# Shorter tail of the last expert: split final up-projection, tile-major closing down-projections, per-tile semaphores for the gathered sums

A Trainium2 kernel in raw Bass, reviewed for correctness before it was run.

## The reference

~~~python
import numpy as np
import jax
import jax.numpy as jnp
def _softmax(x, axis=-1):
    return jax.nn.softmax(x, axis=axis)
def _gelu(x):
    return jax.nn.gelu(x, approximate=True)
def _silu(x):
    return jax.nn.silu(x)
def _sigmoid(x):
    return jax.nn.sigmoid(x)
def _layernorm(x, axis=-1, eps=1e-05):
    m = jnp.mean(x, axis=axis, keepdims=True)
    v = jnp.var(x, axis=axis, keepdims=True)
    return (x - m) / jnp.sqrt(v + eps)
def _scatter_add(tgt, idx, src, axis=0):
    return tgt.at[idx].add(src)
def _segment_sum(src, seg, n):
    return jax.ops.segment_sum(src, seg, n)
kernel_name = 'mk_xattn_ffn_d1_seqx_r4_4ec89c'
def setup_inputs(seed: int=0):
    np.random.seed(seed)
    _w = jnp.asarray
    def _rec_inputs():
        import jax
        import jax.numpy as jnp
        _rk = jax.random.key(seed)
        x = 7.22e-05 + 1 * jax.random.normal(jax.random.fold_in(_rk, 1), (16, 128, 256), jnp.float32)
        _lenS = 128 - jax.random.randint(jax.random.fold_in(_rk, 7), (16,), 0, max(1, 128 // 4) + 1, jnp.int32)
        _lenS2 = 128 - jax.random.randint(jax.random.fold_in(_rk, 8), (16,), 0, max(1, 128 // 4) + 1, jnp.int32)
        _ctx_1024P = jax.random.normal(jax.random.fold_in(_rk, 11), (16, 16, 256), jnp.float32)
        _ctx_1024c = jax.random.dirichlet(jax.random.fold_in(_rk, 511), 0.3 * jnp.ones((16,), jnp.float32), (16, 128))
        _ctx_1024t = jnp.einsum('bsk,bkd->bsd', _ctx_1024c, _ctx_1024P)
        _ctx_1024t = _ctx_1024t * jax.lax.rsqrt(jnp.mean(jnp.square(_ctx_1024t)) + 1e-12) * 0.953939
        ctx_1024 = 0.00191187 + 0.999416 * (_ctx_1024t + 0.3 * jax.random.normal(jax.random.fold_in(_rk, 611), (16, 128, 256), jnp.float32))
        return (x, ctx_1024)
    x, ctx_1024 = _rec_inputs()
    def _L0_xattn_setup():
        import jax, jax.numpy as jnp
        import numpy as np
        EPS = 1e-06
        def _rmsnorm(x, w, eps=EPS):
            x32 = x.astype(jnp.float32)
            var = jnp.mean(x32 * x32, axis=-1, keepdims=True)
            return (x32 * jax.lax.rsqrt(var + eps)).astype(x.dtype) * w
        key = jax.random.key(seed)
        ks = jax.random.split(key, 6)
        B, S, K, H = (4, 512, 64, 256)
        return {'hidden_states': jax.random.normal(ks[0], (B, S, H), jnp.float32), 'memory_state': jax.random.normal(ks[1], (B, K, H), jnp.float32), 'q_w': jax.random.normal(ks[2], (H, H), jnp.float32) * (1.0 / np.sqrt(H)), 'k_w': jax.random.normal(ks[3], (H, H), jnp.float32) * (1.0 / np.sqrt(H)), 'norm_w': jnp.ones((H,), jnp.float32), 'gate_w': jax.random.normal(ks[4], (H, H), jnp.float32) * 0.02, 'gate_b': jnp.zeros((H,), jnp.float32)}
    _L0_xattn_all = _L0_xattn_setup()
    _L0_xattn_in = {k: v for k, v in _L0_xattn_all.items() if k in ('q_w', 'k_w', 'norm_w', 'gate_w', 'gate_b')}
    del _L0_xattn_all
    def _L0_ffn_setup():
        import jax, jax.numpy as jnp
        import numpy as np
        S, B, D, E, C, FF = (512, 4, 256, 8, 512, 1024)
        N = S * B
        key = jax.random.key(seed)
        ks = jax.random.split(key, 7)
        return {'hidden_states': jax.random.normal(ks[0], (S, B, D), dtype=jnp.float32), 'combine_weights': jax.random.uniform(ks[1], (N, E), dtype=jnp.float32), 'top_idx': jax.random.randint(ks[2], (C, E), 0, N, dtype=jnp.int64), 'W1': jax.random.normal(ks[3], (E, D, FF), dtype=jnp.float32) * (1.0 / np.sqrt(D)), 'b1': jnp.zeros((E, FF), dtype=jnp.float32), 'W2': jax.random.normal(ks[4], (E, FF, D), dtype=jnp.float32) * (1.0 / np.sqrt(FF)), 'b2': jnp.zeros((E, D), dtype=jnp.float32)}
    _L0_ffn_all = _L0_ffn_setup()
    _L0_ffn_in = {k: v for k, v in _L0_ffn_all.items() if k in ('combine_weights', 'top_idx', 'W1', 'b1', 'W2', 'b2')}
    del _L0_ffn_all
    return {'x': x, 'ctx_1024': ctx_1024, 'L0_xattn_q_w': _L0_xattn_in['q_w'], 'L0_xattn_k_w': _L0_xattn_in['k_w'], 'L0_xattn_norm_w': _L0_xattn_in['norm_w'], 'L0_xattn_gate_w': _L0_xattn_in['gate_w'], 'L0_xattn_gate_b': _L0_xattn_in['gate_b'], 'L0_ffn_combine_weights': _L0_ffn_in['combine_weights'], 'L0_ffn_top_idx': _L0_ffn_in['top_idx'], 'L0_ffn_W1': _L0_ffn_in['W1'], 'L0_ffn_b1': _L0_ffn_in['b1'], 'L0_ffn_W2': _L0_ffn_in['W2'], 'L0_ffn_b2': _L0_ffn_in['b2']}
def reference(x, ctx_1024, L0_xattn_q_w, L0_xattn_k_w, L0_xattn_norm_w, L0_xattn_gate_w, L0_xattn_gate_b, L0_ffn_combine_weights, L0_ffn_top_idx, L0_ffn_W1, L0_ffn_b1, L0_ffn_W2, L0_ffn_b2):
    import jax
    import jax.numpy as jnp
    def _L0_xattn_ref(hidden_states, memory_state, q_w, k_w, norm_w, gate_w, gate_b):
        import jax, jax.numpy as jnp
        import numpy as np
        EPS = 1e-06
        def _rmsnorm(x, w, eps=EPS):
            x32 = x.astype(jnp.float32)
            var = jnp.mean(x32 * x32, axis=-1, keepdims=True)
            return (x32 * jax.lax.rsqrt(var + eps)).astype(x.dtype) * w
        B, S, H = hidden_states.shape
        K = memory_state.shape[1]
        scale = 1.0 / np.sqrt(H)
        normed = _rmsnorm(hidden_states, norm_w)
        v_pool = jnp.concatenate([normed, memory_state], axis=1)
        q = jnp.einsum('bsh,oh->bso', normed, q_w)
        k = jnp.einsum('bth,oh->bto', v_pool, k_w)
        logits = jnp.einsum('bsd,btd->bst', q, k) * scale
        local = jnp.tril(jnp.ones((S, S), bool))
        mask = jnp.concatenate([local, jnp.ones((S, K), bool)], axis=1)
        logits = jnp.where(mask[None], logits, -jnp.inf)
        attn = jax.nn.softmax(logits, axis=-1)
        h_tilde = jnp.einsum('bst,bth->bsh', attn, v_pool)
        alpha = jax.nn.sigmoid(jnp.einsum('bsh,oh->bso', hidden_states, gate_w) + gate_b)
        return (1.0 - alpha) * hidden_states + alpha * h_tilde
    def _L0_ffn_ref(hidden_states, combine_weights, top_idx, W1, b1, W2, b2):
        import jax, jax.numpy as jnp
        import numpy as np
        S, B, D, E, C, FF = (512, 4, 256, 8, 512, 1024)
        N = S * B
        s, b, d = hidden_states.shape
        x = hidden_states.reshape(-1, d)
        tok = top_idx.T
        gathered = x[tok]
        h = jax.nn.gelu(jnp.einsum('ecd,edf->ecf', gathered, W1) + b1[:, None, :])
        out_e = jnp.einsum('ecf,efd->ecd', h, W2) + b2[:, None, :]
        e_ids = jnp.arange(tok.shape[0])[:, None]
        w = combine_weights[tok, e_ids]
        weighted = (out_e * w[..., None]).reshape(-1, d)
        out = jnp.zeros_like(x).at[tok.reshape(-1)].add(weighted)
        return out.reshape(s, b, d)
    x = x + _L0_xattn_ref(_layernorm(x, axis=-1), ctx_1024, L0_xattn_q_w, L0_xattn_k_w, L0_xattn_norm_w, L0_xattn_gate_w, L0_xattn_gate_b)
    x = x + _L0_ffn_ref(_layernorm(x, axis=-1), L0_ffn_combine_weights, L0_ffn_top_idx, L0_ffn_W1, L0_ffn_b1, L0_ffn_W2, L0_ffn_b2)
    return x
_drawn_inputs = setup_inputs
def setup_inputs(seed=0):
    import zlib
    import numpy as np
    out = dict(_drawn_inputs(seed))
    spreads = {'L0_xattn_norm_w': (1.0, 0.6),
     'L0_xattn_gate_b': (0.0, 0.47),
     'L0_ffn_b1': (0.0, 0.1),
     'L0_ffn_b2': (0.0, 0.1)}
    factors = {}
    for name, (base, spread) in spreads.items():
        noise = np.random.default_rng([zlib.crc32(name.encode()), seed]).standard_normal(out[name].shape)
        drawn = base * np.exp(spread * noise) if base else spread * noise
        out[name] = jnp.asarray(drawn.astype(out[name].dtype))
    for name, factor in factors.items():
        out[name] = (out[name] * factor).astype(out[name].dtype)
    return out
~~~

## The kernel before

This version passed the check below.

Parts that the change does not touch are left out, as marked.

~~~python
import concourse.bass as bass
from concourse import mybir
from contextlib import ExitStack
def build_xattn_moe(nc, x_in, ctx_in, q_w, k_w, norm_w, gate_w, gate_b, comb_w, top_idx, W1, b1, W2, b2, out):
    F32, F32R, BF16, I32, U32 = (mybir.dt.float32, mybir.dt.float32r, mybir.dt.bfloat16,
                                 mybir.dt.int32, mybir.dt.uint32)
    ALU, ACT = mybir.AluOpType, mybir.ActivationFunctionType
    ds = bass.ds
    P = 128
    NB, S, H = x_in.shape
    N = NB * S
    KH = H // P
    NPAIR = NB // 2
    SCALE = float(H) ** -0.5
    C, NE = top_idx.shape
    FF = W1.shape[2]
    NF = FF // P
    NT = C // P
    ROW = H + NE
    LN_EPS, RMS_EPS = 1e-5, 1e-6
    PIECE = 512
    W1C = KH * FF
    WC = W1C + NF * H
    X_GROUPS = ((0, 2), (2, 4), (4, 10), (10, NB))
    IDX_PARTS = 8
    NCH = 4
    CH = WC // NCH
    DUP = 1024.0
    SKIP = 4096.0
    MASKED = -1e30
    LAST = 7
    NG = 4
    assert NPAIR == LAST + 1 and NE == LAST + 1
    ctx = ExitStack()
    with ctx:
        def sb(name, shape, dt=F32):
            return ctx.enter_context(nc.sbuf_tensor(name, shape, dt))
        def sem(name):
            return ctx.enter_context(nc.semaphore(name))
        rows_dram = nc.dram_tensor("token_rows", [N, ROW], F32, kind="Internal").ap()
# ... lines 41 to 102 left out
        xg = x_all[:, 0:2 * NT * ROW].rearrange("p (s t r) -> p s t r", s=2, t=NT)
        accg = x_all[:, 2 * NT * ROW:2 * NT * ROW + NT * H].rearrange("p (t h) -> p t h", h=H)
        seen = normed[:, :, :, :].rearrange("p s b h -> p (s b h)").bitcast(BF16)\
            .rearrange("p (t c) -> p t c", t=NT)
        b2_bc = hn_cnat[:, :, :].rearrange("p a c -> p (a c)")
        g32 = keysT[:, :, :, :, :].rearrange("p s f k c -> p (s f) (k c)")
        g_hi = [g_hi_own[:, 0, :], g_hi_own[:, 1, :]] + [m[:, :, :].rearrange("p k h -> p (k h)") for m in (M_hi, M_lo)]
        g_lo = [g_lo_own[:, 0, :], g_lo_own[:, 1, :]] + [m[:, :, :].rearrange("p k h -> p (k h)")
                                                         for m in (gateT_hi, gateT_lo)]
        newrow = h[:, :, :, :].rearrange("p s b h -> p (s b) h")
        banks = [ctx.enter_context(nc.psum_tensor(f"bank{i}", [P, 512], F32)) for i in range(8)]
        ps_hnT = banks[0][:, :].rearrange("p (k b t) -> p k b t", k=KH, b=2)
        ps_cT = banks[1][:, :].rearrange("p (k b t) -> p k b t", k=KH, b=2)
        ps_q = banks[2][:, :].rearrange("p (k t) -> p k t", k=KH)
        ps_log = [banks[3][:, 0:2 * S], banks[4][:, 0:2 * S]]
        ps_gate = banks[5][:, :].rearrange("p (b t) -> p b t", b=2)
        ps_pT = banks[6][:, :].rearrange("p (b j s) -> p b j s", b=2, j=2)
        ps_pv = banks[7][:, :].rearrange("p (b t) -> p b t", b=2)
        ps_up = banks[0:2]
        ps_xT = banks[2:4]
        ps_down = [b[:, 0:H] for b in banks[4:8]]
        ps_xT0 = [[banks[2 + 4 * half + k][:, 0:C // 2] for k in range(KH)] for half in range(2)]
        x_in_s = [sem(f"x_loaded{g}") for g in range(4)]
        c_in_s = [sem(f"ctx_loaded{s}") for s in range(2)]
        wts_in = sem("qk_weights_loaded")
        gatew_in = sem("gate_weight_loaded")
        bc_in = sem("broadcasts_loaded")
        nwT_in = sem("norm_w_by_partition_loaded")
        bias_in = sem("bias_loaded")
        b2_in = sem("b2_loaded")
        idx_in = sem("idx_loaded")
        idxrows_in = sem("idx_rows_loaded")
        comb_in = sem("combine_copied")
        w_in = [sem(f"w_chunk_loaded{c}") for c in range(NCH)]
        consts = sem("pool_constants")
        ident_rdy = sem("ident_ready")
# ... lines 139 to 170 left out
        mix_rdy = sem("mixed_ready")
        xh_rdy = sem("x_plus_h_ready")
        x2_rdy = sem("x2_ready")
        st2 = sem("x2_stats")
        ve_rdy = sem("x2_var_eps_ready")
        rstd_rdy = sem("x2_rstd_ready")
        shift_rdy = sem("x2_shift_ready")
        xn_rdy = sem("xn2_ready")
        x2_out = [sem(f"x2_stored{s}") for s in range(2)]
        xn_out = [sem(f"xn2_stored{s}") for s in range(2)]
        whi_rdy = sem("w_hi_ready")
        wlo0_rdy = sem("expert0_w_lo_ready")
        wlo_rdy = sem("w_lo_ready")
        xg_in = [sem(f"rows_gathered{s}") for s in range(2)]
        first_rows_in = [sem(f"first_rows_gathered{t}") for t in range(NT)]
        acc_in = sem("sums_gathered")
        scat = sem("sums_scattered")
        xT_mm = sem("rows_transposed")
        xhi_rdy = sem("x_hi_ready")
        xlo_rdy = sem("x_lo_ready")
        up_mm = sem("up_product")
        g_rdy = sem("gelu_done")
        last_g_half = sem("last_gelu_first_half")
        last_glo_half = sem("last_g_lo_first_half")
        glo_rdy = sem("g_lo_ready")
        out_mm = sem("expert_output")
        accb_rdy = sem("bias_added_to_sums")
        new_rdy = sem("new_sums_ready")
        tot_rdy = sem("slot_totals")
        skip_rdy = sem("skip_ready")
        fac_rdy = sem("factor_ready")
        sidx_rdy = sem("scatter_idx_ready")
        waits_taken = sem("waits_taken")
        block = ctx.enter_context(nc.Block(no_gpsimd_drain=True))
        def take_waits(eng):
            eng.sem_inc(waits_taken, 1)
        def each_item(eng, body):
# ... lines 208 to 222 left out
        def steps_of(e):
            if is_first(e):
                return [(0, 0), (1, 0), (0, 1), (1, 1)] + [(f, None) for f in range(2, NF)]
            return [(f, None) for f in range(NF)]
        def steps_before(e):
            return 0 if is_first(e) else NF * e + 2
        def steps_until(e):
            return NF * e + NF + 2
        def side_work(e, j):
            if is_first(e):
                return {0: None, 1: 0, 2: None, 3: 1}.get(j, j - 2)
            return j
        def step_slots(half):
            return slice(0, C) if half is None else slice(half * C // 2, (half + 1) * C // 2)
        def step_tiles(half):
# ... lines 238 to 240 left out
        def is_first(item):
            return isinstance(item, int) and item == 0
        def is_last(item):
            return isinstance(item, int) and item == LAST
        def w_chunk(e, c):
# ... lines 246 to 253 left out
        def _(sp):
# ... lines 255 to 285 left out
            rows_v = rows_dram.rearrange("(b s) r -> s b r", s=S)
            def load_lists(part):
                n = C * NE // IDX_PARTS
                row_broadcast(idx_rows[:, part * n:(part + 1) * n],
                              top_idx.rearrange("c e -> (c e)")[part * n:(part + 1) * n]).then_inc(idxrows_in, 16)
            load_lists(0)
            load_lists(1)
# ... lines 293 to 322 left out
        def _(pool):
# ... lines 324 to 354 left out
            def attention(p, s, use):
# ... lines 356 to 361 left out
                if not is_last(p):
                    if not is_first(p):
                        pool.wait_ge(pv_mm, p)
                        take_waits(pool)
                    normed_rows(p + 1, 1 - s)
                if is_first(p):
# ... lines 368 to 378 left out
            pool.wait_ge(consts, 4)
            for t in range(NT - 1):
                seen_tile(t)
            rstd(LAST, 1)
            seen_tile(NT - 1)
            expert0_lo(LAST)
            idx = bass.IndirectOffsetOnAxis
            flat = out.rearrange("b s h -> (b s) h")
            def list_of(e, t):
                return idx(idx_all[:, t, e:e + 1].bitcast(U32), 0)
            def gather_rows(e, s):
                for t in range(NT):
                    g.indirect_dma_start(xg[:, s, t, :], None, rows_dram, list_of(e, t)).then_inc(xg_in[s], 16)
            def gather_sums(e):
                for t in range(NT):
                    g.indirect_dma_start(accg[:, t, :], None, flat, list_of(e, t)).then_inc(acc_in, 16)
            def scatter_sums(e):
                for t in range(NT):
                    pool.wait_ge(new_rdy, NT * e + t + 1)
                    take_waits(pool)
                    g.indirect_dma_start(flat, idx(sidx[:, t:t + 1].bitcast(U32), 0), newrow[:, t, :], None,
                                         bounds_check=N - 1, oob_is_err=False).then_inc(scat, 16)
            pool.wait_ge(comb_in, 16)
            for s in range(2):
                pool.wait_ge(xn_out[s], 16 * (NPAIR // 2) + 16 + 16 * s)
                pool.wait_ge(x2_out[s], 16 * (NPAIR // 2) + 16)
            pool.wait_ge(idx_in, 16)
            for t in range(NT):
                g.indirect_dma_start(xg[:, 0, t, :], None, rows_dram, list_of(0, t)).then_inc(first_rows_in[t], 16)
            gather_rows(1, 1)
            def expert(e, s):
                if e > 0:
                    scatter_sums(e - 1)
                    pool.wait_ge(scat, 16 * NT * e)
                    take_waits(pool)
                gather_sums(e)
                if e + 2 < NE:
                    pool.wait_ge(fac_rdy, e + 1)
                    take_waits(pool)
                    gather_rows(e + 2, s)
            for e in range(NE):
# ... lines 420 to 423 left out
        def _(act):
# ... lines 425 to 432 left out
            def hn_transposed(p, s):
                act.wait_ge(hnT_mm, p + 1)
                a.copy(hnT_hi[:, s, :, :], ps_hnT.rearrange("p k b t -> p k (b t)"))
            def query(p):
                act.wait_ge(q_mm, p + 1)
                a.copy(qT[:, :, :], ps_q).then_inc(q_ev, 1)
            def context_transposed(p, s):
                act.wait_ge(cT_mm, p + 1)
                a.copy(keysT[:, s, :, :, S:2 * S].rearrange("p b k t -> p k b t"), ps_cT).then_inc(cT_ev, 1)
            def M_high(m):
                act.wait_ge(setup_mm, m + 1)
                a.activation(M_hi[:, m, :], ps_log[m], ACT.Copy, scale=norm_wT[:, m:m + 1]).then_inc(setup_ev, 1)
            act.wait_ge(warm_rdy, 1)
            a.activation(rinv[:, :], junk[:, 0:2], ACT.Copy, scale=1.0)
            act.wait_ge(nwT_in, 16)
            M_high(0)
            hn_transposed(0, 0)
# ... lines 450 to 452 left out
            context_transposed(0, 0)
            act.wait_ge(setup_mm, 3)
            a.copy(gateT_hi[:, :, :], ps_gate).then_inc(setup_ev, 1)
            hn_transposed(1, 1)
            normed_transposed(1, 1)
            def normalised_x2(r, s, use):
                act.wait_ge(xn_out[s], 16 * use + 16)
                act.wait_ge(shift_rdy, r + 1)
                for b in range(2):
                    a.activation(xn2[:, s, b, :], x2[:, s, b, :], ACT.Identity, bias=shift2[:, s, b:b + 1],
                                 scale=rstd2[:, s, b:b + 1]).then_inc(xn_rdy, 1)
            def expert0_hi(p):
                col = ds(p * PIECE, PIECE)
                a.copy(w_hi[:, 0, col], w_raw[:, col]).then_inc(whi_rdy, 1)
            def attention(p, s, use):
                for b in range(2):
                    act.wait_ge(neg_rdy, 2 * p + b + 1)
                    a.activation(probs[:, b, :], probs[:, b, :], ACT.Exp, bias=neg_mx[:, b:b + 1], scale=SCALE,
                                 accum_out=rsum[:, b:b + 1]).then_inc(exp_rdy, 1)
                if has_second_next(p):
                    hn_transposed(p + 2, s)
                act.wait_ge(pT_mm, p + 1)
                a.copy(probsT, ps_pT).then_inc(pT_ev, 1)
                if has_second_next(p):
                    normed_transposed(p + 2, s)
                act.wait_ge(gate_rdy, 2 * p + 2)
                a.activation(gate_t, gate_t, ACT.Tanh, scale=0.5).then_inc(tanh_rdy, 1)
                if not is_last(p):
                    query(p + 1)
                    context_transposed(p + 1, 1 - s)
                if is_first(p):
                    for c in range(NCH):
                        act.wait_ge(w_in[c], 16)
                if not is_last(p):
                    expert0_hi(p)
                if not is_first(p):
                    normalised_x2(p - 1, 1 - s, use if s == 1 else use - 1)
            each_pair(act, attention)
            normalised_x2(LAST, 1, 3)
            expert0_hi(NPAIR - 1)
            act.wait_ge(setup_mm, 4)
            a.copy(biasT[:, :], banks[0][:, 0:NE * NF]).then_inc(setup_ev, 1)
            def x_hi_part(e, s):
                for k in range(KH):
                    act.wait_ge(xT_mm, x_parts_before(e) + k + 1)
                    a.copy(x_hi[:, s, k, :], ps_xT[k][:, :]).then_inc(xhi_rdy, 1)
            def first_x_hi(half):
                for k in range(KH):
                    act.wait_ge(xT_mm, KH * half + k + 1)
                    a.copy(x_hi[:, 0, k, step_slots(half)], ps_xT0[half][k]).then_inc(xhi_rdy, 1)
            a.activation(rinv[:, :], junk[:, 0:2], ACT.Gelu_apprx_tanh)
            first_x_hi(0)
            def expert(e, s, use):
                for j, (f, half) in enumerate(steps_of(e)):
                    c = step_slots(half)
                    act.wait_ge(up_mm, steps_before(e) + j + 1)
                    bias = biasT[:, ds(e * NF + f, 1)]
                    if is_last(e) and j == NF - 1:
                        for part in range(2):
                            c = step_slots(part)
                            a.activation(g32[:, f % NG, c], ps_up[j % 2][:, c], ACT.Gelu_apprx_tanh, bias=bias)
                            a.activation(g_hi[f % NG][:, c], ps_up[j % 2][:, c], ACT.Gelu_apprx_tanh, bias=bias)\
                                .then_inc(last_g_half if part == 0 else g_rdy, 1)
                        continue
                    a.activation(g32[:, f % NG, c], ps_up[j % 2][:, c], ACT.Gelu_apprx_tanh, bias=bias)
                    a.activation(g_hi[f % NG][:, c], ps_up[j % 2][:, c], ACT.Gelu_apprx_tanh, bias=bias)\
                        .then_inc(g_rdy, 1)
                    if is_first(e) and j == 1:
                        first_x_hi(1)
                    part = side_work(e, j)
                    if part is not None and not is_last(e):
                        if part % 2 == 0:
                            act.wait_ge(w_in[part // 2], 16 * e + 32)
                        col = slice(part * PIECE, (part + 1) * PIECE)
                        a.copy(w_hi[:, 1 - s, col], w_raw[:, col]).then_inc(whi_rdy, 1)
                        if part == 4:
                            x_hi_part(e + 1, 1 - s)
            each_item(act, expert)
        @block.vector
        def _(dve):
# ... lines 533 to 622 left out
            def aggr2(p, s):
                for b in range(2):
                    dve.wait_ge(st2, 4 * p + b + 1)
                    take_waits(dve)
                    v.bn_aggr(mv2[:, s, b, :], bn6b[:, b, :]).then_inc(st2, 1)
                dve.wait_ge(st2, 4 * p + 4)
                v.tensor_scalar(var_eps[:, s, :], mv2[:, s, :, 1], LN_EPS, None, ALU.add).then_inc(ve_rdy, 1)
            def shift(r, s):
                dve.wait_ge(rstd_rdy, r + 1)
                v.scalar_tensor_tensor(shift2[:, s, :], mv2[:, s, :, 0], -1.0, rstd2[:, s, :], ALU.mult, ALU.mult)\
                    .then_inc(shift_rdy, 1)
            def attention(p, s, use):
                last_use = use if s == 1 else use - 1
                if not is_first(p):
                    if has_second_next(p):
                        dve.wait_ge(n_rdy, p + 1)
                        take_waits(dve)
                        hn_rows(p + 2, s)
                    finish_diff(p - 1, 1 - s)
                    dve.wait_ge(pT_mm, p)
                for b in range(2):
                    dve.wait_ge(log_mm, 2 * p + b + 1)
                    take_waits(dve)
                    v.tensor_tensor_reduce(out=probs[:, b, :], in0=ps_log[b], in1=causal[:, :], scale=1.0,
                                           scalar=-3.0e38, op0=ALU.add, op1=ALU.max, accum_out=mx[:, b:b + 1])\
                        .then_inc(log_rdy, 1)
                for b in range(2):
                    dve.wait_ge(log_rdy, 2 * p + b + 1)
                    v.tensor_scalar(neg_mx[:, b:b + 1], mx[:, b:b + 1], -SCALE, None, ALU.mult).then_inc(neg_rdy, 1)
                if not is_first(p):
                    mix(p - 1)
# ... lines 654 to 709 left out
            for b in range(2):
                dve.wait_ge(last_steps, b + 3)
                x2_half = v.scalar_tensor_tensor(x2[:, last_s, b, :], diff[:, b, :], 0.5,
                                                 x_plus_h[:, last_s, b * H:(b + 1) * H], ALU.mult, ALU.add)
                x2_half.then_inc(last_steps if b == 0 else x2_rdy, 1)
            for b in range(2):
                if b == 0:
                    dve.wait_ge(last_steps, 5)
                else:
                    dve.wait_ge(x2_rdy, NPAIR)
                v.bn_stats(bn6b[:, b, :], x2[:, last_s, b, :]).then_inc(st2, 1)
            aggr2(NPAIR - 1, last_s)
            shift(NPAIR - 1, last_s)
            def first_x_lo(half):
                for k in range(KH):
                    c = step_slots(half)
                    dve.wait_ge(xhi_rdy, KH * half + k + 1)
                    v.tensor_tensor(x_lo[:, 0, k, c], ps_xT0[half][k], x_hi[:, 0, k, c].bitcast(F32), ALU.subtract)\
                        .then_inc(xlo_rdy, 1)
            first_x_lo(0)
            def x_lo_part(e, s):
                for k in range(KH):
                    dve.wait_ge(xhi_rdy, x_parts_before(e) + k + 1)
                    v.tensor_tensor(x_lo[:, s, k, :], ps_xT[k][:, :], x_hi[:, s, k, :].bitcast(F32), ALU.subtract)\
                        .then_inc(xlo_rdy, 1)
            def add_bias(e, tiles):
                dve.wait_ge(acc_in, 16 * NT * (e + 1))
                dve.wait_ge(fac_rdy, e + 1)
                for t in tiles:
                    v.scalar_tensor_tensor(accg[:, t, :], b2_bc[:, ds(e * H, H)], factor[:, t:t + 1], accg[:, t, :],
                                           ALU.mult, ALU.add).then_inc(accb_rdy, 1)
            def new_sums(e, tiles):
                dve.wait_ge(accb_rdy, NT * e + NT)
                for t in tiles:
                    dve.wait_ge(out_mm, NT * e + t + 1)
                    v.scalar_tensor_tensor(newrow[:, t, :], ps_down[t], factor[:, t:t + 1],
                                           accg[:, t, :], ALU.mult, ALU.add).then_inc(new_rdy, 1)
            TOTALS_AT = (1, 2, 3, 4)
            rows_by_expert = idx_rows[:, :].rearrange("p (c e) -> p e c", e=NE)
            def slot_total(e, t):
                v.scalar_tensor_tensor(junk[:, :], rows_by_expert[:, ds(e, 1), :].rearrange("p a c -> p (a c)"),
                                       idx_f[:, ds(t * NE + e, 1)], seen[:, t, :], ALU.is_equal, ALU.mult,
                                       accum_out=total[:, t:t + 1]).then_inc(tot_rdy, 1)
            def expert(e, s, use):
                for j, (f, half) in enumerate(steps_of(e)):
                    c = step_slots(half)
                    if j == 1 and not is_first(e):
                        new_sums(e - 1, range(NT))
                    if is_last(e) and j == NF - 1:
                        for part in range(2):
                            c = step_slots(part)
                            if part == 0:
                                dve.wait_ge(last_g_half, 1)
                            else:
                                dve.wait_ge(g_rdy, steps_until(e))
                            v.tensor_tensor(g_lo[f % NG][:, c], g32[:, f % NG, c], g_hi[f % NG][:, c].bitcast(F32),
                                            ALU.subtract).then_inc(last_glo_half if part == 0 else glo_rdy, 1)
                        continue
                    dve.wait_ge(g_rdy, steps_before(e) + j + 1)
                    v.tensor_tensor(g_lo[f % NG][:, c], g32[:, f % NG, c], g_hi[f % NG][:, c].bitcast(F32), ALU.subtract)\
                        .then_inc(glo_rdy, 1)
                    if is_first(e) and j == 1:
                        first_x_lo(1)
# ... lines 773 to 775 left out
                    if not is_last(e):
                        col = slice(part * PIECE, (part + 1) * PIECE)
                        dve.wait_ge(whi_rdy, 8 * e + 8 + part + 1)
                        v.tensor_tensor(w_lo[:, 1 - s, col], w_raw[:, col], w_hi[:, 1 - s, col].bitcast(F32),
                                        ALU.subtract).then_inc(wlo_rdy, 1)
                        if part == 5:
                            x_lo_part(e + 1, 1 - s)
                    if part in TOTALS_AT:
                        n = TOTALS_AT.index(part)
                        if is_first(e) and n == 0:
                            dve.wait_ge(idxrows_in, 16 * IDX_PARTS)
                            dve.wait_ge(idx_rdy, 1)
                            dve.wait_ge(seen_rdy, NT)
                        if not is_first(e):
                            dve.wait_ge(tot_rdy, NT * e + n)
                        elif n:
                            dve.wait_ge(tot_rdy, n)
                        slot_total(e, n)
                    if part == NF - 3:
                        dve.wait_ge(tot_rdy, NT * e + NT)
                        v.tensor_tensor(factor[:, :], total[:, :],
                                        xg[:, s, :, ds(e + H, 1)].rearrange("p t a -> p (t a)"), ALU.mult)\
                            .then_inc(fac_rdy, 1)
                        v.tensor_scalar(skip_f[:, :], total[:, :], DUP, SKIP, ALU.is_ge, ALU.mult).then_inc(skip_rdy, 1)
                        dve.wait_ge(skip_rdy, e + 1)
                        if not is_first(e):
                            dve.wait_ge(scat, 16 * NT * e)
                        v.tensor_tensor(sidx[:, :], skip_f[:, :],
                                        idx_f[:, :].rearrange("p (t e) -> p t e", e=NE)[:, :, ds(e, 1)]
                                        .rearrange("p t a -> p (t a)"), ALU.add).then_inc(sidx_rdy, 1)
                        if is_first(e):
                            dve.wait_ge(b2_in, 16)
                        if is_last(e):
                            add_bias(e, range(NT))
                    if part >= NF - 2 and not is_last(e):
                        add_bias(e, range(NT // 2) if part == NF - 2 else range(NT // 2, NT))
            each_item(dve, expert)
            dve.wait_ge(sidx_rdy, NE)
            new_sums(LAST, range(NT))
        @block.tensor
        def _(pe):
            t_ = nc.tensor
            def keep_warm(n):
                for _ in range(n):
                    t_.matmul(banks[5][:, :], junk[:, 0:P], junk[:, :], start=True, stop=True)
            pe.wait_ge(warm_rdy, 1)
            keep_warm(9)
            pe.wait_ge(wts_in, 32)
            pe.wait_ge(ident_rdy, 2)
            def M_rows(m):
                for k in range(KH):
                    last = t_.matmul(ps_log[m], wts[:, 0, k, m * P:(m + 1) * P], wts[:, 1, k, :],
                                     start=(k == 0), stop=(k == KH - 1))
                last.then_inc(setup_mm, 1)
            def hn_transposes(p, s):
                pe.wait_ge(hn_rdy, 2 * p + 2)
                if not is_first(p):
                    pe.wait_ge(hnT_lo_rdy, p)
                for k in range(KH):
                    for b in range(2):
                        last = t_.transpose(ps_hnT[:, k, b, :], hn[:, s, b, k * P:(k + 1) * P], ident[:, :])
                last.then_inc(hnT_mm, 1)
            def three_passes(dst, lhs_hi, lhs_lo, rhs_hi, rhs_lo, first, last_one):
                t_.matmul(dst, lhs_hi, rhs_hi, start=first, stop=False)
                t_.matmul(dst, lhs_hi, rhs_lo, start=False, stop=False)
                return t_.matmul(dst, lhs_lo, rhs_hi, start=False, stop=last_one)
            def context_transposes(p, s, use):
                pe.wait_ge(c_in_s[s], 16 * use + 16)
                for k in range(KH):
                    for b in range(2):
                        last = t_.transpose(ps_cT[:, k, b, :], cnat[:, s, b, k * P:(k + 1) * P], ident[:, :])
                last.then_inc(cT_mm, 1)
            def query(p, s):
                pe.wait_ge(hnT_lo_rdy, p + 1)
                for m in range(KH):
                    c = slice(m * P, (m + 1) * P)
                    for k in range(KH):
                        last = three_passes(ps_q[:, m, :], M_hi[:, k, c], M_lo[:, k, c], hnT_hi[:, s, k, :],
                                            hnT_lo[:, s, k, :], k == 0, k == KH - 1)
                last.then_inc(q_mm, 1)
            M_rows(0)
            hn_transposes(0, 0)
# ... lines 858 to 862 left out
            for k in range(KH):
                for o in range(KH):
                    last = t_.transpose(ps_gate[:, k, o * P:(o + 1) * P], wts[:, 2, o, k * P:(k + 1) * P], ident[:, :])
            last.then_inc(setup_mm, 1)
            hn_transposes(1, 1)
            def attention(p, s, use):
                pe.wait_ge(q_ev, p + 1)
                pe.wait_ge(cT_ev, p + 1)
                for b in range(2):
                    if not is_first(p):
                        pe.wait_ge(log_rdy, 2 * p - 1 + b)
                    for k in range(KH):
                        last = t_.matmul(ps_log[b], qT[:, k, b * S:(b + 1) * S], keysT[:, s, b, k, :],
                                         start=(k == 0), stop=(k == KH - 1))
                    last.then_inc(log_mm, 1)
                if is_first(p):
                    pe.wait_ge(setup_lo, 3)
                else:
                    pe.wait_ge(gate_rdy, 2 * p)
                for b in range(2):
                    c = slice(b * S, (b + 1) * S)
                    for k in range(KH):
                        last = three_passes(ps_gate[:, b, :], hnT_hi[:, s, k, c], hnT_lo[:, s, k, c],
                                            gateT_hi[:, k, :], gateT_lo[:, k, :], k == 0, k == KH - 1)
                last.then_inc(gate_mm, 1)
                if has_second_next(p):
                    hn_transposes(p + 2, s)
# ... lines 890 to 892 left out
                for b in range(2):
                    for j in range(2):
                        last = t_.transpose(ps_pT[:, b, j, :], probs[:, b, j * S:(j + 1) * S], ident[:, :])
                last.then_inc(pT_mm, 1)
                if not is_last(p):
                    query(p + 1, 1 - s)
# ... lines 899 to 902 left out
                for b in range(2):
                    for j in range(2):
                        values = normed if j == 0 else cnat
                        last = t_.matmul(ps_pv[:, b, :], probsT[:, b, j, :], values[:, s, b, :],
                                         start=(j == 0), stop=(j == 1))
                last.then_inc(pv_mm, 1)
            each_pair(pe, attention)
            pe.wait_ge(bias_in, 16)
            t_.transpose(banks[0][:, 0:NE * NF], bias_rows[:, :], ident[0:NE * NF, 0:NE * NF]).then_inc(setup_mm, 1)
            def rows_transposed(e, s, rounds):
                pe.wait_ge(xg_in[s], 16 * NT * rounds)
                pe.wait_ge(xlo_rdy, x_parts_before(e))
                for k in range(KH):
                    for t in range(NT):
                        last = t_.transpose(ps_xT[k][:, t * P:(t + 1) * P], xg[:, s, t, k * P:(k + 1) * P], ident[:, :])
                    last.then_inc(xT_mm, 1)
            def w_lo_wait(e, pieces):
                if is_first(e):
# ... lines 921 to 923 left out
            def up(e, s, j):
                f, half = steps_of(e)[j]
                cols = step_slots(half)
                if not (is_first(e) and j < 2):
                    pe.wait_ge(g_rdy, steps_before(e) + j - 1)
                dst = ps_up[j % 2][:, cols]
                if f == 0:
                    w_lo_wait(e, 4)
                    for k in range(KH):
                        c = slice(k * FF, k * FF + P)
                        pe.wait_ge(xhi_rdy, x_parts_before(e) + KH * (half or 0) + k + 1)
                        t_.matmul(dst, w_hi[:, s, c], x_hi[:, s, k, cols], start=(k == 0), stop=False)
                        t_.matmul(dst, w_lo[:, s, c], x_hi[:, s, k, cols], start=False, stop=False)
                    for k in range(KH):
                        pe.wait_ge(xlo_rdy, x_parts_before(e) + KH * (half or 0) + k + 1)
                        last = t_.matmul(dst, w_hi[:, s, k * FF:k * FF + P], x_lo[:, s, k, cols], start=False,
                                         stop=(k == KH - 1))
                    last.then_inc(up_mm, 1)
                    return
                for k in range(KH):
                    c = slice(k * FF + f * P, k * FF + (f + 1) * P)
                    last = three_passes(dst, w_hi[:, s, c], w_lo[:, s, c], x_hi[:, s, k, cols], x_lo[:, s, k, cols],
                                        k == 0, k == KH - 1)
                last.then_inc(up_mm, 1)
            def down(e, s, j):
                f, half = steps_of(e)[j]
                if f == 0:
                    w_lo_wait(e, 8)
                by_halves = is_last(e) and j == -1
                if by_halves:
                    pe.wait_ge(last_glo_half, 1)
                else:
                    pe.wait_ge(glo_rdy, steps_before(e) + j + 1 if j >= 0 else steps_until(e) + j + 1)
                for t in step_tiles(half):
                    if by_halves and t == NT // 2:
                        pe.wait_ge(glo_rdy, steps_until(e))
                    if f == 0 and not is_first(e):
                        pe.wait_ge(new_rdy, NT * e - NT + t + 1)
                    g = slice(t * P, (t + 1) * P)
                    c = slice(W1C + f * H, W1C + (f + 1) * H)
                    last = three_passes(ps_down[t], g_hi[f % NG][:, g], g_lo[f % NG][:, g], w_hi[:, s, c],
                                        w_lo[:, s, c], f == 0, f == NF - 1)
                    if f == NF - 1:
                        last.then_inc(out_mm, 1)
            for s in range(2):
                pe.wait_ge(xn_out[s], 16 * (NPAIR // 2) + 16 + 16 * s)
            keep_warm(8)
            for t in range(NT):
                pe.wait_ge(first_rows_in[t], 16)
                half, col = t // (NT // 2), t % (NT // 2) * P
                for k in range(KH):
                    last = t_.transpose(ps_xT0[half][k][:, col:col + P], xg[:, 0, t, k * P:(k + 1) * P], ident[:, :])
                    if t % (NT // 2) == NT // 2 - 1:
                        last.then_inc(xT_mm, 1)
                if t % 2 == 0:
                    keep_warm(2 - t // 2)
# ... lines 980 to 982 left out
            def expert(e, s, use):
                if is_first(e):
                    down(e, s, 0)
                    up(e, s, 2)
                else:
                    up(e, s, 0)
                    down(e - 1, 1 - s, -2)
                    up(e, s, 1)
                    down(e - 1, 1 - s, -1)
                    up(e, s, 2)
                    down(e, s, 0)
                for j in range(3, len(steps_of(e))):
                    if side_work(e, j) == 4 and not is_last(e):
                        rows_transposed(e + 1, 1 - s, use + 1)
                    up(e, s, j)
                    down(e, s, j - 2)
            each_item(pe, expert)
            down(LAST, 1, -2)
            down(LAST, 1, -1)
_INS = ['x', 'ctx_1024', 'L0_xattn_q_w', 'L0_xattn_k_w', 'L0_xattn_norm_w', 'L0_xattn_gate_w', 'L0_xattn_gate_b',
        'L0_ffn_combine_weights', 'L0_ffn_top_idx', 'L0_ffn_W1', 'L0_ffn_b1', 'L0_ffn_W2', 'L0_ffn_b2']
def kernel(**inputs):
    import numpy as _np
    import concourse.bacc as _bacc
    from concourse import mybir as _mybir
    from concourse.bass_utils import run_bass_kernel_spmd as _run
    nc = _bacc.Bacc("TRN2", target_bir_lowering=False, num_devices=1)
    arrays, args = {}, []
    for name in _INS:
        a = _np.ascontiguousarray(inputs[name])
        arrays[f"in_{name}_dram"] = a
        args.append(nc.dram_tensor(f"in_{name}_dram", a.shape, _mybir.dt.from_np(a.dtype), kind="ExternalInput").ap())
    args.append(nc.dram_tensor("out_0_dram", inputs["x"].shape, _mybir.dt.float32, kind="ExternalOutput").ap())
    build_xattn_moe(nc, *args)
    r = _run(nc, [arrays], core_ids=[0])
    return r.results[0]["out_0_dram"]
~~~

## The change

The change shortens the serial tail of the mixture-of-experts phase. The last up-projection step of the last expert is computed in two slot halves in two PSUM banks, so that the GELU of the first half overlaps the matmuls of the second. The last three down-projection steps then run tile by tile, so each token tile finishes early and can be summed and scattered while the next is still accumulating. The gathered sums get one semaphore per tile, and bias addition for the last expert is interleaved with the final sums.

~~~diff
--- before.py
+++ after.py
@@ -119,8 +119,9 @@
         ps_pT = banks[6][:, :].rearrange("p (b j s) -> p b j s", b=2, j=2)
         ps_pv = banks[7][:, :].rearrange("p (b t) -> p b t", b=2)
         ps_up = banks[0:2]
         ps_xT = banks[2:4]
+        ps_up_last = [banks[2], banks[1]]
         ps_down = [b[:, 0:H] for b in banks[4:8]]
         ps_xT0 = [[banks[2 + 4 * half + k][:, 0:C // 2] for k in range(KH)] for half in range(2)]
         x_in_s = [sem(f"x_loaded{g}") for g in range(4)]
         c_in_s = [sem(f"ctx_loaded{s}") for s in range(2)]
@@ -182,9 +183,10 @@
         wlo0_rdy = sem("expert0_w_lo_ready")
         wlo_rdy = sem("w_lo_ready")
         xg_in = [sem(f"rows_gathered{s}") for s in range(2)]
         first_rows_in = [sem(f"first_rows_gathered{t}") for t in range(NT)]
-        acc_in = sem("sums_gathered")
+        acc_in = [sem(f"sums_gathered{t}") for t in range(NT)]
+        last_up_half = sem("last_up_first_half")
         scat = sem("sums_scattered")
         xT_mm = sem("rows_transposed")
         xhi_rdy = sem("x_hi_ready")
         xlo_rdy = sem("x_lo_ready")
@@ -390,9 +392,9 @@
                 for t in range(NT):
                     g.indirect_dma_start(xg[:, s, t, :], None, rows_dram, list_of(e, t)).then_inc(xg_in[s], 16)
             def gather_sums(e):
                 for t in range(NT):
-                    g.indirect_dma_start(accg[:, t, :], None, flat, list_of(e, t)).then_inc(acc_in, 16)
+                    g.indirect_dma_start(accg[:, t, :], None, flat, list_of(e, t)).then_inc(acc_in[t], 16)
             def scatter_sums(e):
                 for t in range(NT):
                     pool.wait_ge(new_rdy, NT * e + t + 1)
                     take_waits(pool)
@@ -504,17 +506,21 @@
             first_x_hi(0)
             def expert(e, s, use):
                 for j, (f, half) in enumerate(steps_of(e)):
                     c = step_slots(half)
-                    act.wait_ge(up_mm, steps_before(e) + j + 1)
                     bias = biasT[:, ds(e * NF + f, 1)]
                     if is_last(e) and j == NF - 1:
                         for part in range(2):
                             c = step_slots(part)
-                            a.activation(g32[:, f % NG, c], ps_up[j % 2][:, c], ACT.Gelu_apprx_tanh, bias=bias)
-                            a.activation(g_hi[f % NG][:, c], ps_up[j % 2][:, c], ACT.Gelu_apprx_tanh, bias=bias)\
+                            if part == 0:
+                                act.wait_ge(last_up_half, 1)
+                            else:
+                                act.wait_ge(up_mm, steps_until(e))
+                            a.activation(g32[:, f % NG, c], ps_up_last[part][:, c], ACT.Gelu_apprx_tanh, bias=bias)
+                            a.activation(g_hi[f % NG][:, c], ps_up_last[part][:, c], ACT.Gelu_apprx_tanh, bias=bias)\
                                 .then_inc(last_g_half if part == 0 else g_rdy, 1)
                         continue
+                    act.wait_ge(up_mm, steps_before(e) + j + 1)
                     a.activation(g32[:, f % NG, c], ps_up[j % 2][:, c], ACT.Gelu_apprx_tanh, bias=bias)
                     a.activation(g_hi[f % NG][:, c], ps_up[j % 2][:, c], ACT.Gelu_apprx_tanh, bias=bias)\
                         .then_inc(g_rdy, 1)
                     if is_first(e) and j == 1:
@@ -732,17 +738,19 @@
                     dve.wait_ge(xhi_rdy, x_parts_before(e) + k + 1)
                     v.tensor_tensor(x_lo[:, s, k, :], ps_xT[k][:, :], x_hi[:, s, k, :].bitcast(F32), ALU.subtract)\
                         .then_inc(xlo_rdy, 1)
             def add_bias(e, tiles):
-                dve.wait_ge(acc_in, 16 * NT * (e + 1))
                 dve.wait_ge(fac_rdy, e + 1)
                 for t in tiles:
+                    dve.wait_ge(acc_in[t], 16 * e + 16)
+                    take_waits(dve)
                     v.scalar_tensor_tensor(accg[:, t, :], b2_bc[:, ds(e * H, H)], factor[:, t:t + 1], accg[:, t, :],
                                            ALU.mult, ALU.add).then_inc(accb_rdy, 1)
             def new_sums(e, tiles):
-                dve.wait_ge(accb_rdy, NT * e + NT)
                 for t in tiles:
+                    dve.wait_ge(accb_rdy, NT * e + t + 1)
                     dve.wait_ge(out_mm, NT * e + t + 1)
+                    take_waits(dve)
                     v.scalar_tensor_tensor(newrow[:, t, :], ps_down[t], factor[:, t:t + 1],
                                            accg[:, t, :], ALU.mult, ALU.add).then_inc(new_rdy, 1)
             TOTALS_AT = (1, 2, 3, 4)
             rows_by_expert = idx_rows[:, :].rearrange("p (c e) -> p e c", e=NE)
@@ -804,15 +812,18 @@
                                         idx_f[:, :].rearrange("p (t e) -> p t e", e=NE)[:, :, ds(e, 1)]
                                         .rearrange("p t a -> p (t a)"), ALU.add).then_inc(sidx_rdy, 1)
                         if is_first(e):
                             dve.wait_ge(b2_in, 16)
-                        if is_last(e):
-                            add_bias(e, range(NT))
+                    if is_last(e) and part == NF - 2:
+                        add_bias(e, range(1))
                     if part >= NF - 2 and not is_last(e):
                         add_bias(e, range(NT // 2) if part == NF - 2 else range(NT // 2, NT))
             each_item(dve, expert)
             dve.wait_ge(sidx_rdy, NE)
-            new_sums(LAST, range(NT))
+            for t in range(NT):
+                new_sums(LAST, range(t, t + 1))
+                if t + 1 < NT:
+                    add_bias(LAST, range(t + 1, t + 2))
         @block.tensor
         def _(pe):
             t_ = nc.tensor
             def keep_warm(n):
@@ -939,25 +950,42 @@
                         last = t_.matmul(dst, w_hi[:, s, k * FF:k * FF + P], x_lo[:, s, k, cols], start=False,
                                          stop=(k == KH - 1))
                     last.then_inc(up_mm, 1)
                     return
+                if is_last(e) and j == NF - 1:
+                    for part in range(2):
+                        cols = step_slots(part)
+                        for k in range(KH):
+                            c = slice(k * FF + f * P, k * FF + (f + 1) * P)
+                            last = three_passes(ps_up_last[part][:, cols], w_hi[:, s, c], w_lo[:, s, c],
+                                                x_hi[:, s, k, cols], x_lo[:, s, k, cols], k == 0, k == KH - 1)
+                        last.then_inc(last_up_half if part == 0 else up_mm, 1)
+                    return
                 for k in range(KH):
                     c = slice(k * FF + f * P, k * FF + (f + 1) * P)
                     last = three_passes(dst, w_hi[:, s, c], w_lo[:, s, c], x_hi[:, s, k, cols], x_lo[:, s, k, cols],
                                         k == 0, k == KH - 1)
                 last.then_inc(up_mm, 1)
+            def last_downs(s):
+                for t in range(NT):
+                    for f in range(NF - 3, NF):
+                        if f < NF - 1:
+                            pe.wait_ge(glo_rdy, steps_before(LAST) + f + 1)
+                        elif t < NT // 2:
+                            pe.wait_ge(last_glo_half, 1)
+                        else:
+                            pe.wait_ge(glo_rdy, steps_until(LAST))
+                        g = slice(t * P, (t + 1) * P)
+                        c = slice(W1C + f * H, W1C + (f + 1) * H)
+                        last = three_passes(ps_down[t], g_hi[f % NG][:, g], g_lo[f % NG][:, g], w_hi[:, s, c],
+                                            w_lo[:, s, c], False, f == NF - 1)
+                    last.then_inc(out_mm, 1)
             def down(e, s, j):
                 f, half = steps_of(e)[j]
                 if f == 0:
                     w_lo_wait(e, 8)
-                by_halves = is_last(e) and j == -1
-                if by_halves:
-                    pe.wait_ge(last_glo_half, 1)
-                else:
-                    pe.wait_ge(glo_rdy, steps_before(e) + j + 1 if j >= 0 else steps_until(e) + j + 1)
+                pe.wait_ge(glo_rdy, steps_before(e) + j + 1 if j >= 0 else steps_until(e) + j + 1)
                 for t in step_tiles(half):
-                    if by_halves and t == NT // 2:
-                        pe.wait_ge(glo_rdy, steps_until(e))
                     if f == 0 and not is_first(e):
                         pe.wait_ge(new_rdy, NT * e - NT + t + 1)
                     g = slice(t * P, (t + 1) * P)
                     c = slice(W1C + f * H, W1C + (f + 1) * H)
@@ -994,12 +1022,12 @@
                 for j in range(3, len(steps_of(e))):
                     if side_work(e, j) == 4 and not is_last(e):
                         rows_transposed(e + 1, 1 - s, use + 1)
                     up(e, s, j)
-                    down(e, s, j - 2)
+                    if not (is_last(e) and j == NF - 1):
+                        down(e, s, j - 2)
             each_item(pe, expert)
-            down(LAST, 1, -2)
-            down(LAST, 1, -1)
+            last_downs(1)
 _INS = ['x', 'ctx_1024', 'L0_xattn_q_w', 'L0_xattn_k_w', 'L0_xattn_norm_w', 'L0_xattn_gate_w', 'L0_xattn_gate_b',
         'L0_ffn_combine_weights', 'L0_ffn_top_idx', 'L0_ffn_W1', 'L0_ffn_b1', 'L0_ffn_W2', 'L0_ffn_b2']
 def kernel(**inputs):
     import numpy as _np
~~~

## The check

The check is the build for the chip, then a run in the instruction-level simulator with its race detector on. The run must end, and the outputs must be finite and agree with the reference within bounds. The ways it can end:

A. it passes
B. a data race: two accesses to the same memory (SBUF, PSUM or DRAM) that nothing orders, a PSUM bank conflict among them
C. a semaphore race: a wait that different increments can meet, or an increment or clear that is not ordered with a wait and can change what the wait sees
D. deadlock or hang: instructions wait on each other for ever, whether the build finds the cycle, the simulator stops, or the run times out
E. NaN or inf turns up in an output or on the way
F. wrong values: finite, but they differ from the reference by more than the check allows
G. a read of memory that was never written or still holds another tile's data, or an access out of bounds
H. the build refuses the kernel: no space, an operand or instruction that the hardware rules do not allow, or a check of the builder such as low-precision accumulation
I. the chip stops the program with an error

## The review, before the run

Constants used below: NF=8, NT=4, LAST=7, `steps_before(7)`=58, `steps_until(7)`=66.

**PSUM banks of the split step.**
- Part 0 goes to `banks[2]`, which is `ps_xT[0]`. Its last readers are the ACT `x_hi` copy and the DVE `x_lo` subtract for expert 7. PE waited for both in `up(7, s, 0)` through `xhi_rdy` and `xlo_rdy`, and no transposes follow, because `rows_transposed` is guarded by `not is_last(e)`. Safe.
- Part 1 goes to `banks[1]`, last read by ACT at step 5. PE waits `g_rdy >= 58+7-1 = 64`, which is the end of step 5. Safe.
- ACT may read bank 0 (step 6) and bank 2 while PE writes bank 1. No two engines share a bank.

**Semaphore counts.**
- `up_mm` is incremented once in the split step, by part 1, and reaches 66. ACT part 1 waits 66, and part 0 waits the single increment of `last_up_half`.
- `g_rdy` and `glo_rdy` still end at 66.
- `last_downs` waits `glo_rdy` 64 and 65 for f=5 and f=6. For f=7 it waits `last_glo_half` for tiles 0 and 1, and 66 for tiles 2 and 3.
- `out_mm` gets one increment per tile, 29 to 32, in the order in which `new_sums` waits.

**Coverage of down steps.** `down(e, s, 0)` plus j=3..6 gives f=0..4. j=7 is skipped, and `last_downs` adds 5, 6 and 7 with start False. Each tile has its own bank, so accumulation continues correctly. Only summation grouping in time changes, so numerics hold.

**GELU ring.** f=5, 6 and 7 use slots 1, 2 and 3. Slot 3 was last read by `down` of f=3, which precedes `up(6)` on PE, so `last_up_half` implies that it is free. DVE's earlier read of `g32` slot 3 is implied by that same `down`.

**Bias and sums.**
- `accb_rdy` is 28 before the last expert. `add_bias(7, range(1))` makes it 29, and the closing loop alternates, so each wait `NT*e + t + 1` is met by the matching DVE increment.
- The last expert leaves step j=7 by `continue`, and part 6 is reached exactly once, at j=6.
- `factor` is covered by `fac_rdy >= 8`.
- Each `acc_in[t]` receives 16 per expert. The next gather follows `new_rdy` and `scat`, so no two gathers share one semaphore in flight.
- `newrow` reuse is protected by the DVE wait `scat >= 448` at part 5.

**Deadlock.** DVE's wait on `acc_in[0]` at part 6 needs scatter 6, which needs `new_sums(6)` at j=1. Nothing in that chain needs later DVE work. PE reaches the split step without waiting for that bias add.

**Least trusted place: DRAM `flat` in the last expert.** Formerly all four gathers of the sums were awaited before any `new_sums`. Now `new_rdy` = 29 follows only `acc_in[0]`, and the pool then scatters tile 0 into `flat`. The gathers of tiles 1 to 3 read the same tensor, and no semaphore puts them before that scatter.

With 512 draws from 2048 rows, duplicates across tiles are certain. If the first occurrence is the one kept, tile 0 writes rows that later gathers read. The values survive, because a duplicate slot goes to `SKIP` and its sum is discarded.

The Trainium skill, page "DMA: Bandwidth & Descriptors", says that nothing orders DMAs across the 16 engines, so a detector using exact rows and no queue order could report this. Against that, the passing version already had four mutually unawaited scatters into `flat`. A whole-tensor footprint without queue order should have flagged those. The gathers and scatters also share one pool queue, and the gathers are issued well before the first scatter.

**Remaining.** Four more semaphores and extra `waits_taken` increments are harmless, since nothing shown waits on that semaphore. Shapes of the half slices match the older code.

Chances: A 0.60, B 0.28, C 0.03, D 0.03, E 0.01, F 0.02, G 0.01, H 0.015, I 0.005.

Forecast: A

## The result

The version failed with a data race.

~~~text
RaceCondition: Single-core race (core 0)
WRITE(out_0_dram) without proper synchronization with prior op READ(out_0_dram) that updates sums_gathered1 to 128, but this WRITE only waited on sums_gathered1 >= 112. Both are SDMA packets (numbered per (queue, engine) ring, over the whole run, in the order their producers registered them): prior is packet #89 on SWDGE queue 0 (qPoolDynamic) engine 12; current is packet #92 on SWDGE queue 0 (qPoolDynamic) engine 1: different SDMA engines of one queue, and nothing but a waited semaphore orders packets across engines. Remedy: wait the earlier DMA's semaphore before issuing the later one, or ke [cut]
Prior Instruction I-676 :  PL DMACopy out=[dt.float32@x_all_set+2368:[[4096, 128], [1, 256]]] in=[dt.float32@out_0_dram_set:[[256, 2048], [1, 256]], dt.uint32@idx_all_set+15:[[32, 128], [1, 1]], R[Pool_last_index_674]] queue=qPoolDynamic mode=Copy oob_is_err=True cce_op=AluOpType.bypass single_packet=False ant_dge_precooked=False  update:S[sums_gathered1]+=16
Current Instruction I-687 :  PL DMACopy out=[dt.float32@out_0_dram_set:[[256, 2048], [1, 256]]] in=[dt.float32@h_set:[[1024, 128], [1, 256]], dt.uint32@sidx_set:[[4, 128], [1, 1]], R[Pool_val_2047_685]] queue=qPoolDynamic mode=Copy oob_is_err=False cce_op=AluOpType.bypass single_packet=False ant_dge_precooked=False  update:S[sums_scattered]+=16
~~~

## The repair

A later version passed the same check. Against the failing version:

~~~diff
--- before.py
+++ after.py
@@ -390,18 +390,21 @@
                 return idx(idx_all[:, t, e:e + 1].bitcast(U32), 0)
             def gather_rows(e, s):
                 for t in range(NT):
                     g.indirect_dma_start(xg[:, s, t, :], None, rows_dram, list_of(e, t)).then_inc(xg_in[s], 16)
             def gather_sums(e):
                 for t in range(NT):
                     g.indirect_dma_start(accg[:, t, :], None, flat, list_of(e, t)).then_inc(acc_in[t], 16)
             def scatter_sums(e):
                 for t in range(NT):
+                    pool.wait_ge(acc_in[t], 16 * e + 16)
+                    take_waits(pool)
+                for t in range(NT):
                     pool.wait_ge(new_rdy, NT * e + t + 1)
                     take_waits(pool)
                     g.indirect_dma_start(flat, idx(sidx[:, t:t + 1].bitcast(U32), 0), newrow[:, t, :], None,
                                          bounds_check=N - 1, oob_is_err=False).then_inc(scat, 16)
             pool.wait_ge(comb_in, 16)
             for s in range(2):
                 pool.wait_ge(xn_out[s], 16 * (NPAIR // 2) + 16 + 16 * s)
                 pool.wait_ge(x2_out[s], 16 * (NPAIR // 2) + 16)
             pool.wait_ge(idx_in, 16)
~~~

## Why

**The fault.** The closing phase of the last expert lets the first scatter into `out` start while gathers from `out` are still unawaited. `gather_sums(e)` issues four indirect DMAs that read `flat`, one per tile. `scatter_sums(e)` issues four that write `flat`, and each waits only for `new_rdy`. The ordering between the two groups therefore has to come through the vector engine.

**Before the change.** `add_bias` began with `dve.wait_ge(acc_in, 16 * NT * (e + 1))`, and `new_sums` began with `dve.wait_ge(accb_rdy, NT * e + NT)`. No `new_rdy` increment of an expert could come before all four of its gathers had landed.

**After the change.** `add_bias` waits per tile, `dve.wait_ge(acc_in[t], 16 * e + 16)`, and `new_sums` waits `NT * e + t + 1`.
- For experts 0 to 6 the order survives. Both halves of `add_bias` (parts 6 and 7) come before `new_sums(e - 1, range(NT))` in the next expert's trip.
- For the last expert, only `add_bias(e, range(1))` runs in the step loop. The closing loop then runs `new_sums` for tile 0 before `add_bias` for tile 1.

So `new_rdy` reaches 29 with only `acc_in[0] >= 128` awaited, and the pool issues the scatter of tile 0.

**How the message comes about.**
- The prior read takes its indices at `idx_all_set+15`. With eight experts per tile, 15 = 1·8 + 7, which is tile 1 of expert 7.
- Its destination is `x_all_set+2368` = 2112 + 256, which is `accg` tile 1. It raises `sums_gathered1` to 16·8 = 128.
- The current write takes `h_set` and `sidx_set` without offset, which is tile 0.
- The last value of `acc_in[1]` known to the writer is 16·6 + 16 = 112, from `add_bias` of expert 6.

The packets sit on engines 12 and 1 of one queue, and the tool does not count the shared queue as an order across engines.

**The repair.** `scatter_sums` now waits `acc_in[t] >= 16 * e + 16` for all four tiles before its first scatter. For the last expert that is 128 on each semaphore. No scatter can be issued before every gather has landed, so this cures the ordering fault rather than hiding it. The gathers precede these waits on the pool, so no cycle arises. For experts 0 to 6 the waits repeat what `new_rdy` already implied. The vector engine keeps its tile-by-tile closing loop.

**What has nothing to do with it.** `ps_up_last`, `last_up_half` and `last_downs` stay unchanged in the version that passed. Splitting `acc_in` is not the fault in itself. It only makes the weaker waits possible.

**Not settled.**
- Whether the tool compares rows or the whole tensor. Two tiles of 128 draws from 2048 rows share about 128·128/2048 = 8 pairs, so a row comparison would almost surely find an overlap if a token's first slot is the one kept. The lines that decide this are left out.
- Why the mutually unawaited scatters raise no report. Disjoint kept rows would explain it, but the lines that fill `seen` are left out.
- Whether the added `take_waits(pool)` is needed. No wait on `waits_taken` is printed.

## On a chip

The missing order is real on a chip: the Trainium skill's page "DMA: Bandwidth & Descriptors" says that nothing but a waited semaphore orders DMAs across the SDMA engines, so, where a token's kept slot lies in tile 0, a gather of tiles 1 to 3 could read a row that tile 0 is writing. Whether the output would suffer is less clear. If exactly one slot per token is kept, as `DUP`, `SKIP` and `bounds_check=N - 1, oob_is_err=False` suggest, the disturbed slot's sum is discarded. That rests on lines partly left out and was not run.

## The review in hindsight

The review found the exact place. It named `flat` in the last expert, counted `new_rdy` = 29 against `acc_in[0]` alone, and noted that no semaphore puts the gathers of tiles 1 to 3 before the scatter. It then chose A with 0.60 over B with 0.28.

The step that went wrong is "Against that, the passing version already had four mutually unawaited scatters into `flat`. A whole-tensor footprint without queue order should have flagged those." That argues only against a whole-tensor comparison. It says nothing against the other model the review had just named, exact rows without queue order. Under that model, if the first occurrence is the one kept, as the review supposed, the scatters of kept rows are disjoint and pass, while tile 0's writes meet the rows that later gathers read.

The second support, "share one pool queue, and the gathers are issued well before the first scatter", treats issue order as completion order. The skill page cited in the same section denies that.

The precedent that mattered was the pair gather and scatter. In the passing version an expert's gathers were put before its scatters by `dve.wait_ge(acc_in, 16 * NT * (e + 1))`, a line the change deletes. The review's counts for banks, `up_mm`, `glo_rdy`, `out_mm` and `accb_rdy` hold.

## What to carry to other kernels

When one wait for a whole group is split into waits per tile, list every access the old wait ordered as a side effect, not only the buffer it names. Here the wait for the gathered sums also kept an expert's scatters behind all its gathers from the same DRAM tensor. Sharing a DMA queue or being issued earlier does not order two DMAs across SDMA engines; before a later write, wait for the completion of every earlier DMA read it may overlap on another SDMA engine or queue. A pair that passed unflagged is a precedent only for the same kind of pair with the same overlap.
